# GRU recurrence: the pre-tanh candidate moves from an SBUF buffer to spare PSUM columns, and the DVE waits before the state update are reordered

A Trainium2 kernel in raw Bass, reviewed for correctness before it was run.

## The reference

~~~python
import numpy as np
import jax
import jax.numpy as jnp
def _softmax(x, axis=-1):
    return jax.nn.softmax(x, axis=axis)
def _gelu(x):
    return jax.nn.gelu(x, approximate=True)
def _silu(x):
    return jax.nn.silu(x)
def _sigmoid(x):
    return jax.nn.sigmoid(x)
def _layernorm(x, axis=-1, eps=1e-05):
    m = jnp.mean(x, axis=axis, keepdims=True)
    v = jnp.var(x, axis=axis, keepdims=True)
    return (x - m) / jnp.sqrt(v + eps)
def _scatter_add(tgt, idx, src, axis=0):
    return tgt.at[idx].add(src)
def _segment_sum(src, seg, n):
    return jax.ops.segment_sum(src, seg, n)
kernel_name = 'mk_audio_tower_d1_tok_audfeat256_r4_81ca60'
def setup_inputs(seed: int=0):
    np.random.seed(seed)
    _w = jnp.asarray
    def _rec_inputs():
        import jax
        import jax.numpy as jnp
        _rk = jax.random.key(seed)
        x = 7.22013e-05 + 1.00017 * jax.random.normal(jax.random.fold_in(_rk, 1), (16, 750, 64), jnp.float32)
        return x
    x = _rec_inputs()
    def _L0_tok_setup():
        import jax, jax.numpy as jnp
        import numpy as np
        B, T, D = (8, 1024, 64)
        N_RECUR = 2
        TW = 15
        STRIDE = 2
        key = jax.random.key(seed)
        ks = jax.random.split(key, 8)
        glorot = (2.0 / (D + D)) ** 0.5
        X = jax.random.normal(ks[0], (B, T, D), dtype=jnp.float32)
        W_in = jax.random.normal(ks[1], (N_RECUR, D, D), dtype=jnp.float32) * glorot
        b_in = jax.random.normal(ks[2], (N_RECUR, D), dtype=jnp.float32) * 0.05
        W_out = jax.random.normal(ks[3], (N_RECUR, D, D), dtype=jnp.float32) * glorot
        b_out = jax.random.normal(ks[4], (N_RECUR, D), dtype=jnp.float32) * 0.05
        core_diag = jnp.ones((D,), dtype=jnp.float32)
        conv_filter = jax.random.normal(ks[5], (TW,), dtype=jnp.float32) * (2.0 / (TW + 1)) ** 0.5
        return {'X': X, 'W_in': W_in, 'b_in': b_in, 'W_out': W_out, 'b_out': b_out, 'core_diag': core_diag, 'conv_filter': conv_filter, 'stride': STRIDE}
    _L0_tok_all = _L0_tok_setup()
    _L0_tok_in = {k: v for k, v in _L0_tok_all.items() if k in ('W_in', 'b_in', 'W_out', 'b_out', 'core_diag', 'conv_filter')}
    del _L0_tok_all
    def _L0_attn_setup():
        import jax, jax.numpy as jnp
        import numpy as np
        B, S, D = (32, 512, 64)
        LN_EPS = 1e-05
        def layer_norm(x, g, b):
            mu = jnp.mean(x, axis=-1, keepdims=True)
            var = jnp.mean(jnp.square(x - mu), axis=-1, keepdims=True)
            return (x - mu) * jax.lax.rsqrt(var + LN_EPS) * g + b
        def gru_scan(x, w_ih, w_hh, b_ih, b_hh):
            H = w_hh.shape[1]
            xp = jnp.einsum('bsd,hd->bsh', x, w_ih) + b_ih
            xp = jnp.swapaxes(xp, 0, 1)
            h0 = jnp.zeros((x.shape[0], H), x.dtype)
            def step(h, xt):
                gh = h @ w_hh.T + b_hh
                r = jax.nn.sigmoid(xt[:, :H] + gh[:, :H])
                z = jax.nn.sigmoid(xt[:, H:2 * H] + gh[:, H:2 * H])
                n = jnp.tanh(xt[:, 2 * H:] + r * gh[:, 2 * H:])
                h_new = (1.0 - z) * n + z * h
                return (h_new, h_new)
            _, ys = jax.lax.scan(step, h0, xp)
            return jnp.swapaxes(ys, 0, 1)
        key = jax.random.key(seed)
        ks = jax.random.split(key, 16)
        s = 1.0 / np.sqrt(D)
        u = lambda k, shape: jax.random.uniform(k, shape, jnp.float32, -s, s)
        return {'x': jax.random.normal(ks[0], (B, S, D), jnp.float32), 'ln_g': jnp.ones((D,), jnp.float32), 'ln_b': jnp.zeros((D,), jnp.float32), 'fwd_w_ih': u(ks[1], (3 * D, D)), 'fwd_w_hh': u(ks[2], (3 * D, D)), 'fwd_b_ih': u(ks[3], (3 * D,)), 'fwd_b_hh': u(ks[4], (3 * D,)), 'rev_w_ih': u(ks[5], (3 * D, D)), 'rev_w_hh': u(ks[6], (3 * D, D)), 'rev_b_ih': u(ks[7], (3 * D,)), 'rev_b_hh': u(ks[8], (3 * D,)), 'gate_w': u(ks[9], (D, 2 * D)), 'gate_b': u(ks[10], (D,)), 'out_w': u(ks[11], (D, D)), 'out_b': u(ks[12], (D,))}
    _L0_attn_all = _L0_attn_setup()
    _L0_attn_in = {k: v for k, v in _L0_attn_all.items() if k in ('ln_g', 'ln_b', 'fwd_w_ih', 'fwd_w_hh', 'fwd_b_ih', 'fwd_b_hh', 'rev_w_ih', 'rev_w_hh', 'rev_b_ih', 'rev_b_hh', 'gate_w', 'gate_b', 'out_w', 'out_b')}
    del _L0_attn_all
    def _L0_ffn_setup():
        import jax, jax.numpy as jnp
        import numpy as np
        DIM = 64
        HEADS = 8
        NUM_KEYS = 64
        NUM_KV = NUM_KEYS ** 2
        PK_TOPK = 16
        FINAL_TOPK = 16
        DIM_KEY = DIM // 2
        P = 2
        def _pk(x, Wq_pk, pk_keys):
            b, n, _ = x.shape
            q = (x @ Wq_pk).reshape(b, n, P, HEADS, DIM_KEY).transpose(2, 0, 1, 3, 4)
            sim = jnp.einsum('pbnhd,pkhd->pbnhk', q, pk_keys)
            scores, idx = jax.lax.top_k(sim, PK_TOPK)
            idx0 = idx[0]
            idx1 = idx[1] * NUM_KEYS
            index = (idx0[..., :, None] + idx1[..., None, :]).reshape(b, n, HEADS, PK_TOPK * PK_TOPK)
            score = (scores[0][..., :, None] + scores[1][..., None, :]).reshape(b, n, HEADS, PK_TOPK * PK_TOPK)
            final_scores, pk_idx = jax.lax.top_k(score, FINAL_TOPK)
            final_indices = jnp.take_along_axis(index, pk_idx, axis=-1)
            final_scores = jax.nn.softmax(final_scores, axis=-1)
            return (final_scores, final_indices)
        key = jax.random.key(seed)
        ks = jax.random.split(key, 7)
        b, n = (2, 256)
        std = 0.02
        x = jax.random.normal(ks[0], (b, n, DIM), dtype=jnp.float32)
        Wq_pk = jax.random.normal(ks[1], (DIM, P * HEADS * DIM_KEY), dtype=jnp.float32) * std
        pk_keys = jax.random.normal(ks[2], (P, NUM_KEYS, HEADS, DIM_KEY), dtype=jnp.float32) * std
        Wq = jax.random.normal(ks[3], (DIM, HEADS * DIM), dtype=jnp.float32) * std
        keys_table = jax.random.normal(ks[4], (NUM_KV * HEADS, DIM), dtype=jnp.float32) * std
        values_table = jax.random.normal(ks[5], (NUM_KV * HEADS, DIM), dtype=jnp.float32) * std
        Wo = jax.random.normal(ks[6], (DIM * HEADS, DIM), dtype=jnp.float32) * std
        return {'x': x, 'Wq_pk': Wq_pk, 'pk_keys': pk_keys, 'Wq': Wq, 'keys_table': keys_table, 'values_table': values_table, 'Wo': Wo}
    _L0_ffn_all = _L0_ffn_setup()
    _L0_ffn_in = {k: v for k, v in _L0_ffn_all.items() if k in ('Wq_pk', 'pk_keys', 'Wq', 'keys_table', 'values_table', 'Wo')}
    del _L0_ffn_all
    return {'x': x, 'L0_tok_W_in': _L0_tok_in['W_in'], 'L0_tok_b_in': _L0_tok_in['b_in'], 'L0_tok_W_out': _L0_tok_in['W_out'], 'L0_tok_b_out': _L0_tok_in['b_out'], 'L0_tok_core_diag': _L0_tok_in['core_diag'], 'L0_tok_conv_filter': _L0_tok_in['conv_filter'], 'L0_attn_ln_g': _L0_attn_in['ln_g'], 'L0_attn_ln_b': _L0_attn_in['ln_b'], 'L0_attn_fwd_w_ih': _L0_attn_in['fwd_w_ih'], 'L0_attn_fwd_w_hh': _L0_attn_in['fwd_w_hh'], 'L0_attn_fwd_b_ih': _L0_attn_in['fwd_b_ih'], 'L0_attn_fwd_b_hh': _L0_attn_in['fwd_b_hh'], 'L0_attn_rev_w_ih': _L0_attn_in['rev_w_ih'], 'L0_attn_rev_w_hh': _L0_attn_in['rev_w_hh'], 'L0_attn_rev_b_ih': _L0_attn_in['rev_b_ih'], 'L0_attn_rev_b_hh': _L0_attn_in['rev_b_hh'], 'L0_attn_gate_w': _L0_attn_in['gate_w'], 'L0_attn_gate_b': _L0_attn_in['gate_b'], 'L0_attn_out_w': _L0_attn_in['out_w'], 'L0_attn_out_b': _L0_attn_in['out_b'], 'L0_ffn_Wq_pk': _L0_ffn_in['Wq_pk'], 'L0_ffn_pk_keys': _L0_ffn_in['pk_keys'], 'L0_ffn_Wq': _L0_ffn_in['Wq'], 'L0_ffn_keys_table': _L0_ffn_in['keys_table'], 'L0_ffn_values_table': _L0_ffn_in['values_table'], 'L0_ffn_Wo': _L0_ffn_in['Wo']}
def reference(x, L0_tok_W_in, L0_tok_b_in, L0_tok_W_out, L0_tok_b_out, L0_tok_core_diag, L0_tok_conv_filter, L0_attn_ln_g, L0_attn_ln_b, L0_attn_fwd_w_ih, L0_attn_fwd_w_hh, L0_attn_fwd_b_ih, L0_attn_fwd_b_hh, L0_attn_rev_w_ih, L0_attn_rev_w_hh, L0_attn_rev_b_ih, L0_attn_rev_b_hh, L0_attn_gate_w, L0_attn_gate_b, L0_attn_out_w, L0_attn_out_b, L0_ffn_Wq_pk, L0_ffn_pk_keys, L0_ffn_Wq, L0_ffn_keys_table, L0_ffn_values_table, L0_ffn_Wo):
    import jax
    import jax.numpy as jnp
    def _L0_tok_ref(X, W_in, b_in, W_out, b_out, core_diag, conv_filter, stride):
        import jax, jax.numpy as jnp
        import numpy as np
        B, T, D = (8, 1024, 64)
        N_RECUR = 2
        TW = 15
        STRIDE = 2
        out = X
        for i in range(W_in.shape[0]):
            out = jnp.tanh(out @ W_in[i] + b_in[i])
        out = jnp.abs(core_diag)[None, None, :] * out * out
        n = W_out.shape[0]
        for i in range(n):
            out = jnp.tanh(out @ W_out[n - 1 - i] + b_out[n - 1 - i])
        tw = conv_filter.shape[0]
        pad = tw // 2
        out = jnp.pad(out, ((0, 0), (pad, pad), (0, 0)))
        d = out.shape[-1]
        kernel = jnp.broadcast_to(conv_filter[:, None, None], (tw, 1, d))
        out_pool = jax.lax.conv_general_dilated(out, kernel, window_strides=(stride,), padding='VALID', dimension_numbers=('NWC', 'WIO', 'NWC'), feature_group_count=d)
        return out_pool
    def _L0_attn_ref(x, ln_g, ln_b, fwd_w_ih, fwd_w_hh, fwd_b_ih, fwd_b_hh, rev_w_ih, rev_w_hh, rev_b_ih, rev_b_hh, gate_w, gate_b, out_w, out_b):
        import jax, jax.numpy as jnp
        import numpy as np
        B, S, D = (32, 512, 64)
        LN_EPS = 1e-05
        def layer_norm(x, g, b):
            mu = jnp.mean(x, axis=-1, keepdims=True)
            var = jnp.mean(jnp.square(x - mu), axis=-1, keepdims=True)
            return (x - mu) * jax.lax.rsqrt(var + LN_EPS) * g + b
        def gru_scan(x, w_ih, w_hh, b_ih, b_hh):
            H = w_hh.shape[1]
            xp = jnp.einsum('bsd,hd->bsh', x, w_ih) + b_ih
            xp = jnp.swapaxes(xp, 0, 1)
            h0 = jnp.zeros((x.shape[0], H), x.dtype)
            def step(h, xt):
                gh = h @ w_hh.T + b_hh
                r = jax.nn.sigmoid(xt[:, :H] + gh[:, :H])
                z = jax.nn.sigmoid(xt[:, H:2 * H] + gh[:, H:2 * H])
                n = jnp.tanh(xt[:, 2 * H:] + r * gh[:, 2 * H:])
                h_new = (1.0 - z) * n + z * h
                return (h_new, h_new)
            _, ys = jax.lax.scan(step, h0, xp)
            return jnp.swapaxes(ys, 0, 1)
        residual = x
        xn = layer_norm(x, ln_g, ln_b)
        fwd_out = gru_scan(xn, fwd_w_ih, fwd_w_hh, fwd_b_ih, fwd_b_hh)
        rev_out = gru_scan(xn[:, ::-1], rev_w_ih, rev_w_hh, rev_b_ih, rev_b_hh)[:, ::-1]
        g = jax.nn.sigmoid(jnp.concatenate([fwd_out, rev_out], axis=-1) @ gate_w.T + gate_b)
        combined = g * fwd_out + (1.0 - g) * rev_out
        out = combined @ out_w.T + out_b
        return out + residual
    def _L0_ffn_ref(x, Wq_pk, pk_keys, Wq, keys_table, values_table, Wo):
        import jax, jax.numpy as jnp
        import numpy as np
        DIM = 64
        HEADS = 8
        NUM_KEYS = 64
        NUM_KV = NUM_KEYS ** 2
        PK_TOPK = 16
        FINAL_TOPK = 16
        DIM_KEY = DIM // 2
        P = 2
        def _pk(x, Wq_pk, pk_keys):
            b, n, _ = x.shape
            q = (x @ Wq_pk).reshape(b, n, P, HEADS, DIM_KEY).transpose(2, 0, 1, 3, 4)
            sim = jnp.einsum('pbnhd,pkhd->pbnhk', q, pk_keys)
            scores, idx = jax.lax.top_k(sim, PK_TOPK)
            idx0 = idx[0]
            idx1 = idx[1] * NUM_KEYS
            index = (idx0[..., :, None] + idx1[..., None, :]).reshape(b, n, HEADS, PK_TOPK * PK_TOPK)
            score = (scores[0][..., :, None] + scores[1][..., None, :]).reshape(b, n, HEADS, PK_TOPK * PK_TOPK)
            final_scores, pk_idx = jax.lax.top_k(score, FINAL_TOPK)
            final_indices = jnp.take_along_axis(index, pk_idx, axis=-1)
            final_scores = jax.nn.softmax(final_scores, axis=-1)
            return (final_scores, final_indices)
        b, n, d = x.shape
        q = (x @ Wq).reshape(b, n, HEADS, DIM) * DIM ** (-0.5)
        kv_scores, indices = _pk(x, Wq_pk, pk_keys)
        offsets = jnp.arange(HEADS, dtype=indices.dtype) * NUM_KV
        ind = indices + offsets[None, None, :, None]
        k = jnp.einsum('bnhk,bnhkd->bnhd', kv_scores, keys_table[ind])
        v = jnp.einsum('bnhk,bnhkd->bnhd', kv_scores, values_table[ind])
        sim = jnp.einsum('bihd,bjhd->bhij', q, k)
        neg = -jnp.finfo(sim.dtype).max
        causal = jnp.tril(jnp.ones((n, n), dtype=bool))
        sim = jnp.where(causal, sim, neg)
        attn = jax.nn.softmax(sim, axis=-1)
        out = jnp.einsum('bhij,bjhd->bhid', attn, v)
        out = out.transpose(0, 2, 1, 3).reshape(b, n, HEADS * DIM)
        return out @ Wo
    h = _L0_tok_ref(x, L0_tok_W_in, L0_tok_b_in, L0_tok_W_out, L0_tok_b_out, L0_tok_core_diag, L0_tok_conv_filter, 2)
    h = h + _L0_attn_ref(_layernorm(h, axis=-1), L0_attn_ln_g, L0_attn_ln_b, L0_attn_fwd_w_ih, L0_attn_fwd_w_hh, L0_attn_fwd_b_ih, L0_attn_fwd_b_hh, L0_attn_rev_w_ih, L0_attn_rev_w_hh, L0_attn_rev_b_ih, L0_attn_rev_b_hh, L0_attn_gate_w, L0_attn_gate_b, L0_attn_out_w, L0_attn_out_b)
    h = h + _L0_ffn_ref(_layernorm(h, axis=-1), L0_ffn_Wq_pk, L0_ffn_pk_keys, L0_ffn_Wq, L0_ffn_keys_table, L0_ffn_values_table, L0_ffn_Wo)
    return h
_drawn_inputs = setup_inputs
def setup_inputs(seed=0):
    import zlib
    import numpy as np
    out = dict(_drawn_inputs(seed))
    spreads = {'L0_tok_core_diag': (1.0, 0.2), 'L0_attn_ln_g': (1.0, 0.6), 'L0_attn_ln_b': (0.0, 0.558)}
    factors = {'L0_attn_fwd_w_hh': 2.907,
     'L0_attn_fwd_b_ih': 5.897,
     'L0_attn_fwd_b_hh': 8.0,
     'L0_attn_rev_w_hh': 3.361,
     'L0_attn_rev_b_ih': 4.79,
     'L0_attn_rev_b_hh': 8.0,
     'L0_attn_gate_b': 8.0,
     'L0_ffn_Wq_pk': 8.0,
     'L0_ffn_pk_keys': 8.0,
     'L0_ffn_Wq': 64.0,
     'L0_ffn_keys_table': 64.0,
     'L0_ffn_values_table': 8.0,
     'L0_ffn_Wo': 8.0}
    for name, (base, spread) in spreads.items():
        noise = np.random.default_rng([zlib.crc32(name.encode()), seed]).standard_normal(out[name].shape)
        drawn = base * np.exp(spread * noise) if base else spread * noise
        out[name] = jnp.asarray(drawn.astype(out[name].dtype))
    for name, factor in factors.items():
        out[name] = (out[name] * factor).astype(out[name].dtype)
    return out
~~~

## The kernel before

This version passed the check below.

Parts that the change does not touch are left out, as marked.

~~~python
from contextlib import ExitStack
import numpy as np
import concourse.bass as bass
from concourse import mybir
ALU = mybir.AluOpType
ACT = mybir.ActivationFunctionType
AX_X = mybir.AxisListType.X
F32 = mybir.dt.float32
U32 = mybir.dt.uint32
U16 = mybir.dt.uint16
B, T_IN, D = 16, 750, 64
TAPS, STRIDE = 15, 2
T = (T_IN - 1) // STRIDE + 1
PAD = TAPS // 2
PAIRS = B // 2
H, K, NK = 8, 16, 64
TT = 125
NT = T // TT
BLK = T_IN // TT
EPS = 1e-5
LOWEST = -3.0e38
HIGHEST = 3.0e38
HK = H * K
SEGMENTS = []
# ... lines 25 to 30 left out
CAND = sum(na * nb for _, na, nb in SEGMENTS)
PAIR_ROWS = (TT + 1) // 2
GROUP = 16
RING = 3
NG = -(-PAIR_ROWS // GROUP)
GROUPS = [range(g * GROUP, min((g + 1) * GROUP, PAIR_ROWS)) for g in range(NG)]
GH = 4
DH = H - GH
CHUNKS = NK * NK // 128
HALF = CHUNKS // 2
STEPS = DH * HALF
PIECE = 8
SLOTS = 4
PACE, FIRST_PACED = 3, 48
HEADS = NT * H
LEN = 15
CODE = 2 * K
ROWCODE = GH * NK * NK
FIELDS = [
# ... lines 50 to 52 left out
EARLY = [
# ... lines 54 to 57 left out
HALVES = [("pick", CHUNKS * 128), ("moves", 16 * 128), ("drop", 2 * 128), ("iota_keys", NK * K), ("ident", 128), ("place", 2 * DH * K)]
WIDTH = sum(w for _, w in FIELDS)
EARLY_WIDTH = sum(w for _, w in EARLY)
HALVES_WIDTH = sum(w for _, w in HALVES)
V_BTOK, V_CORE, V_LNG, V_LNB, V_FILT = 0, 4, 5, 6, 7
V_GATEB = V_FILT + TAPS
V_OUTB = V_GATEB + 1
V_EPS = V_OUTB + 1
V_SIGN = V_EPS + 1
# ... lines 67 to 72 left out
def build(nc, x, pack, early, halves, table, dense, minus, out):
    hu = nc.dram_tensor("rows_in", (2, B, D, T), F32).ap()
    with ExitStack() as ctx:
        cst = ctx.enter_context(nc.sbuf_tensor("cst", [128, WIDTH], F32))
        keymat = ctx.enter_context(nc.sbuf_tensor("keymat", [68, 1024], F32))
        ps = ctx.enter_context(nc.psum_tensor("ps", [128, 8, 512], F32))
        col = fields(cst, FIELDS)
        with ExitStack() as until_mix:
            hist = until_mix.enter_context(nc.sbuf_tensor("hist", [128, T, B], F32))
            resall = until_mix.enter_context(nc.sbuf_tensor("resall", [128, PAIRS, T], F32))
            with ExitStack() as until_gru:
                def sb(name, shape):
                    return until_gru.enter_context(nc.sbuf_tensor(name, shape, F32))
# ... lines 86 to 95 left out
def token_mixer(nc, x, packs, csts, col, core, steps, resall, ps):
    vec = col["vecs"]
    with ExitStack() as ctx:
        def sb(name, shape):
            return [ctx.enter_context(nc.sbuf_tensor(f"{name}{u}", shape, F32)) for u in range(2)]
        def sem(name):
            return [ctx.enter_context(nc.semaphore(f"a_{name}{u}")) for u in range(2)]
# ... lines 103 to 114 left out
        s_cst, s_setup = (ctx.enter_context(nc.semaphore(n)) for n in ("a_consts_loaded", "a_setup_done"))
# ... lines 116 to 193 left out
        def _(act):
            act.wait_ge(s_cst, 32)
            nc.scalar.activation(core[:], vec[:, V_CORE:V_CORE + 1], ACT.Abs).then_inc(s_setup, 1)
            with act.Fori(0, PAIRS // 2) as g:
                for k, dst in enumerate((one, two, two)):
                    for u in range(2):
                        act.wait_ge(s_l[u], g * 3 + (k + 1))
                        nc.scalar.activation(dst[u][:, :].rearrange("p (a b) -> p a b", a=2), ps[:, 4 * u + 2:4 * u + 4, 0:T],
                                             ACT.Tanh, bias=vec[:, V_BTOK + k:V_BTOK + k + 1]).then_inc(s_th[u], 1)
                for u in range(2):
                    act.wait_ge(s_l3[u], g + 1)
                    nc.scalar.activation(hin[u][:].rearrange("p (a k) d -> p a (k d)", a=2), ps[0:TT, 4 * u:4 * u + 2, 0:384],
                                         ACT.Tanh).then_inc(s_th[u], 1)
                for v in range(2):
                    for u in range(2):
                        act.wait_ge(s_cen[u], g * 2 + (v + 1))
                        nc.scalar.activation(sq[u][:], cen[u][:], ACT.Square).then_inc(s_csq[u], 1)
                    if v == 1:
                        for u in range(2):
                            act.wait_ge(s_rt[u], g + 1)
                            nc.scalar.copy(resall[:, bass.ds(g * 2 + u, 1), :].rearrange("p o t -> p (o t)"),
                                           ps[:, 4 * u + 3, 0:T]).then_inc(s_re[u], 1)
                    for u in range(2):
                        act.wait_ge(s_var[u], g * 2 + (v + 1))
                        nc.scalar.activation(sd[u][:], sd[u][:], ACT.Sqrt, bias=vec[0:TT, V_EPS:V_EPS + 1],
                                             scale=1 / 64).then_inc(s_sd[u], 1)
                for u in range(2):
                    act.wait_ge(s_nt[u], g + 1)
                    scale, shift = vec[0:64, V_LNG:V_LNG + 1], vec[0:64, V_LNB:V_LNB + 1]
                    nc.scalar.activation(steps[0:64, :, bass.ds(g * 2 + u, 1)], ps[0:64, 4 * u, 0:T].unsqueeze(2), ACT.Identity,
                                         bias=shift, scale=scale)
                    nc.scalar.activation(steps[64:128, :, bass.ds(g * 2 + (u + B), 1)], ps[0:64, 4 * u, 0:T][:, ::-1].unsqueeze(2),
                                         ACT.Identity, bias=shift, scale=scale).then_inc(s_pa[u], 1)
        @block.vector
        def _(dve):
            nc.vector.memset(steps[0:64, :, B:], 0.0)
            nc.vector.memset(steps[64:128, :, 0:B], 0.0)
            dve.wait_ge(s_cst, 32)
            dve.wait_ge(s_setup, 1)
            for u in range(2):
                nc.vector.nop().then_inc(s_pa[u], 1)
                nc.vector.nop().then_inc(s_pd[u], 1)
                nc.vector.nop().then_inc(s_re[u], 1)
            def wide(small):
                return small[:].unsqueeze(2).broadcast_to([TT, 6, 64])
            with dve.Fori(0, PAIRS // 2) as g:
                for u in range(2):
                    dve.wait_ge(s_tr[u], g + 2)
                    nc.vector.tensor_copy(xT[u][:].rearrange("p (a b) -> p a b", a=2), ps[:, 4 * u:4 * u + 2, 0:T]).then_inc(s_xT[u], 1)
                for u in range(2):
                    dve.wait_ge(s_th[u], g * 4 + 2)
                    nc.vector.scalar_tensor_tensor(one[u][:, :], two[u][:, :], core[:], two[u][:, :],
                                                   ALU.mult, ALU.mult).then_inc(s_sq[u], 1)
                for v in range(2):
                    src = [ps[0:TT, 4 * u + 2, 0:384].rearrange("p (a d) -> p a d", d=64) if v == 0 else nrm[u][:] for u in range(2)]
                    for u in range(2):
                        if v == 0:
                            dve.wait_ge(s_cv[u], g + 1)
                        else:
                            dve.wait_ge(s_nrm[u], g + 1)
                        nc.vector.reduce_sum(mean[u][:], src[u], axis=AX_X).then_inc(s_sum[u], 1)
                    for u in range(2):
                        dve.wait_ge(s_sum[u], g * 2 + (v + 1))
                        nc.vector.scalar_tensor_tensor(cen[u][:], wide(mean[u]), -1 / 64, src[u], ALU.mult, ALU.add).then_inc(s_cen[u], 1)
                    if v == 1:
                        for u in range(2):
                            nc.vector.tensor_tensor(res[u][:], ps[0:TT, 4 * u + 2, 0:384].rearrange("p (a d) -> p a d", d=64),
                                                    nrm[u][:], ALU.add).then_inc(s_r[u], 1)
                    for u in range(2):
                        dve.wait_ge(s_csq[u], g * 2 + (v + 1))
                        nc.vector.reduce_sum(sd[u][:], sq[u][:], axis=AX_X).then_inc(s_var[u], 1)
                    for u in range(2):
                        dve.wait_ge(s_sd[u], g * 2 + (v + 1))
                        nc.vector.reciprocal(sd[u][:], sd[u][:]).then_inc(s_rec[u], 1)
                    for u in range(2):
                        dve.wait_ge(s_rec[u], g * 2 + (v + 1))
                        nc.vector.tensor_tensor((nrm, twice)[v][u][:], cen[u][:], wide(sd[u]), ALU.mult).then_inc((s_nrm, s_n2)[v][u], 1)
                for u in range(2):
                    dve.wait_ge(s_nt[u], g + 1)
                    scale, shift = vec[64:128, V_LNG:V_LNG + 1], vec[64:128, V_LNB:V_LNB + 1]
                    nc.vector.tensor_scalar(steps[0:64, :, bass.ds(g * 2 + (u + 8), 1)], ps[64:128, 4 * u, 0:T].unsqueeze(2),
                                            scale, shift, ALU.mult, ALU.add)
                    nc.vector.tensor_scalar(steps[64:128, :, bass.ds(g * 2 + (u + 8 + B), 1)],
                                            ps[64:128, 4 * u, 0:T][:, ::-1].unsqueeze(2), scale, shift,
                                            ALU.mult, ALU.add).then_inc(s_pd[u], 1)
def gru(nc, col, steps, states, ps):
    N = 2 * B
    FIRST = 8
    FILL, BUSY_FILL, IDLE_FILL = 8, 7, 11
    chunks = T // LEN
    assert chunks * LEN == T and chunks % 2 == 1
    with ExitStack() as ctx:
        def sb(name, shape, dt=F32):
            return ctx.enter_context(nc.sbuf_tensor(name, shape, dt))
        def sem(name):
            return ctx.enter_context(nc.semaphore(name))
        BF16 = mybir.dt.bfloat16
        r = sb("zero_r", [64, 2, 2 * N])
        npre = sb("n_before_tanh", [64, 2, 2 * N])
        z = sb("z", [64, 2, N])
        keep = sb("zero_one_minus_z", [64, 2, 2 * N])
        mixed = sb("n_zh", [64, 2, 2 * N])
        after = sb("n_h", [64, 2, 2 * N])
        hmov = sb("h_moving", [128, 2, 2 * N])
        total = sb("bias_sum", [128, 4, 64])
        left = sb("bias_left", [128, 4, 64])
        part = [sb(f"bias_part{i}", [128, 4, 64], BF16) for i in range(3)]
        bias = sb("bias", [128, 4, 64], BF16)
        which = sb("which", [128, LEN, N], BF16)
        s_b, s_set = sem("g_bias_chain"), sem("g_places_zeroed")
        s_r, s_n, s_z = sem("g_r_product"), sem("g_n_product"), sem("g_z_product")
        s_rs, s_zs, s_ns = sem("g_r_sigmoid"), sem("g_z_sigmoid"), sem("g_n_tanh")
        s_pre, s_omz, s_zh = sem("g_n_before_tanh"), sem("g_one_minus_z"), sem("g_zh")
        s_h, s_st = sem("g_state_moving"), sem("g_state")
        s_kept, s_passed = sem("g_state_kept"), sem("g_passed")
        BIAS_LINKS = 11
        wih = [col["wih"][:, g * 64:(g + 1) * 64] for g in range(3)]
        whh = [col["whh"][:, g * 64:(g + 1) * 64] for g in range(3)]
        block = ctx.enter_context(nc.Block())
        def run(eng, step):
            with eng.Fori(0, chunks // 2) as i:
                for q in range(2):
                    for j in range(LEN):
                        step(i * (2 * LEN) + (q * LEN + j), q, j, True)
            for j in range(LEN):
                step((chunks - 1) * LEN + j, 0, j, False)
        def rz(gate, q, j, count=1):
            return ps[0:64, 2 * gate + q, j * N:(j + count) * N]
        def pairs(q, j, count=1):
            bank, at = (4 + 2 * q, j) if j < FIRST else (5 + 2 * q, j - FIRST)
            return ps[0:64, bank, at * 2 * N:(at + count) * 2 * N]
        @block.tensor
        def _(pe):
            def mm(out_, lhsT, rhs, start):
                return nc.tensor.matmul(out_, lhsT, rhs, start=start, stop=True, skip_group_check=True)
            def xs(s, count):
                return steps[:, bass.ds(s, count), :].rearrange("p s b -> p (s b)")
            def inputs(s, q, part):
                if part in (0, 3):
                    mm(rz(part // 3, q, 0, LEN), bias[:, part // 3, :], which[:].rearrange("p s b -> p (s b)"), True)
                elif part in (1, 4):
                    mm(rz(part // 3, q, 0, FIRST), wih[part // 3], xs(s, FIRST), False)
                elif part in (2, 5):
                    mm(rz(part // 3, q, FIRST, LEN - FIRST), wih[part // 3], xs(s + FIRST, LEN - FIRST), False)
                else:
                    at, count = (0, FIRST) if part < 9 else (FIRST, LEN - FIRST)
                    places = pairs(q, at, count)
                    if part in (6, 9):
                        mm(places[:, 0::2], bias[:, 3, :], which[:, 0:count].rearrange("p s b -> p (s b)"), True)
                    elif part in (7, 10):
                        mm(places[:, 1::2], bias[:, 2, :], which[:, 0:count].rearrange("p s b -> p (s b)"), False)
                    else:
                        mm(places[:, 1::2], wih[2], xs(s + at, count), False)
            def step(s, q, j, more):
                h = hmov[:, (q * LEN + j) % 2, 1::2]
                pe.wait_ge(s_h, s + 1)
                mm(rz(0, q, j), whh[0], h, False).then_inc(s_r, 1)
                mm(pairs(q, j)[:, 0::2], whh[2], h, False).then_inc(s_n, 1)
                mm(rz(1, q, j), whh[1], h, False).then_inc(s_z, 1)
                if more and 1 <= j <= 12:
                    inputs(s + (LEN - j), 1 - q, j - 1)
                for _ in range(BUSY_FILL if more and 1 <= j <= 12 else IDLE_FILL):
                    mm(ps[64:128, 1 - q, 0:FILL * N], bias[:, 0, :], which[:, 0:FILL].rearrange("p s b -> p (s b)"), True)
            pe.wait_ge(s_b, BIAS_LINKS)
            for part in range(12):
                inputs(0, 0, part)
            run(pe, step)
        @block.scalar
        def _(act):
            def step(s, q, j, more):
                k = (q * LEN + j) % 2
                act.wait_ge(s_r, s + 1)
                nc.scalar.activation(r[:, k, 1::2], rz(0, q, j), ACT.Sigmoid).then_inc(s_rs, 1)
                act.wait_ge(s_z, s + 1)
                nc.scalar.activation(z[:, k, :], rz(1, q, j), ACT.Sigmoid).then_inc(s_zs, 1)
                act.wait_ge(s_pre, s + 1)
                nc.scalar.activation(mixed[:, k, 0::2], npre[:, k, 1::2], ACT.Tanh).then_inc(s_ns, 1)
            act.wait_ge(s_set, 1)
            run(act, step)
        @block.vector
        def _(dve):
            count = [0]
            def link(ins):
                count[0] += 1
                ins.then_inc(s_b, 1)
                dve.wait_ge(s_b, count[0])
            bih, bhh = (col[w].rearrange("p (g d) -> p g d", g=3) for w in ("bih", "bhh"))
            nc.vector.memset(r[:], 0.0)
            nc.vector.memset(keep[:], 0.0).then_inc(s_set, 1)
            nc.vector.memset(after[:], 0.0).then_inc(s_st, 1)
            nc.vector.memset(hmov[:], 0.0).then_inc(s_h, 1)
            dve.wait_ge(s_set, 1)
            dve.wait_ge(s_st, 1)
            dve.wait_ge(s_h, 1)
            nc.vector.tensor_tensor(total[:, 0:2, :], bih[:, 0:2, :], bhh[:, 0:2, :], ALU.add)
            nc.vector.tensor_copy(total[:, 2, :], bih[:, 2, :])
            link(nc.vector.tensor_copy(total[:, 3, :], bhh[:, 2, :]))
            link(nc.vector.tensor_copy(part[0][:], total[:]))
            link(nc.vector.tensor_tensor(left[:], total[:], part[0][:], ALU.subtract))
            link(nc.vector.tensor_copy(part[1][:], left[:]))
            link(nc.vector.tensor_tensor(left[:], left[:], part[1][:], ALU.subtract))
            link(nc.vector.tensor_copy(part[2][:], left[:]))
            link(nc.vector.memset(bias[:], 0.0))
            for i in range(3):
                link(nc.vector.tensor_copy(bias[32 * i:32 * i + 32], part[i][32 * i:32 * i + 32]))
            link(nc.vector.tensor_copy(which[:], col["dirsel"].unsqueeze(1).broadcast_to([128, LEN, N])))
            assert count[0] == BIAS_LINKS
            def step(s, q, j, more):
                k = (q * LEN + j) % 2
                dve.wait_ge(s_rs, s + 1)
                dve.wait_ge(s_n, s + 1)
                nc.vector.tensor_tensor_scan(npre[:, k, :], r[:, k, :], pairs(q, j), 0.0, ALU.mult, ALU.add).then_inc(s_pre, 1)
                dve.wait_ge(s_zs, s + 1)
                nc.vector.tensor_scalar(keep[:, k, 1::2], z[:, k, :], -1.0, 1.0, ALU.mult, ALU.add).then_inc(s_omz, 1)
                dve.wait_ge(s_st, s + 1)
                nc.vector.tensor_tensor(mixed[:, k, 1::2], z[:, k, :], after[:, 1 - k, 1::2], ALU.mult).then_inc(s_zh, 1)
                dve.wait_ge(s_ns, s + 1)
                dve.wait_ge(s_omz, s + 1)
                dve.wait_ge(s_zh, s + 1)
                nc.vector.tensor_tensor_scan(hmov[0:64, 1 - k, 0:N], keep[:, k, 0:N], mixed[:, k, 0:N], 0.0, ALU.mult, ALU.add)
                nc.vector.tensor_tensor_scan(hmov[64:128, 1 - k, N:], keep[:, k, N:], mixed[:, k, N:], 0.0,
                                             ALU.mult, ALU.add).then_inc(s_h, 1)
                dve.wait_ge(s_kept, s + 1)
                nc.vector.tensor_tensor_scan(after[:, k, :], keep[:, k, :], mixed[:, k, :], 0.0, ALU.mult, ALU.add).then_inc(s_st, 1)
            run(dve, step)
        @block.gpsimd
        def _(pool):
            nc.gpsimd.nop().then_inc(s_kept, 2)
            def step(s, q, j, more):
                k = (q * LEN + j) % 2
                pool.wait_ge(s_st, s + 2)
                pool.sem_inc(s_passed, 1)
                nc.gpsimd.tensor_copy(states[:, bass.ds(s, 1), :].rearrange("p o b -> p (o b)"), after[:, k, 1::2]).then_inc(s_kept, 1)
            run(pool, step)
def turn_and_fold(nc, col, states, hist, keymat, ps):
    with nc.semaphore("b_key_product") as s_mm, nc.semaphore("b_copied") as s_cp, nc.Block() as block:
        @block.tensor
        def _(pe):
            for k in range(4):
                last = nc.tensor.matmul(ps[0:64, k, 0:256], col["wqpkT"][:, k * 64:(k + 1) * 64],
                                        col["keys"][:, k * 256:(k + 1) * 256], start=True, stop=True)
            last.then_inc(s_mm, 1)
        @block.scalar
        def _(act):
            nc.scalar.copy(hist[0:64], states[:, :, 0:B]).then_inc(s_cp, 1)
            act.wait_ge(s_mm, 1)
            nc.scalar.copy(keymat[0:64].rearrange("p (k n) -> p k n", k=4), ps[0:64, 0:4, 0:256]).then_inc(s_cp, 1)
            act.wait_ge(s_cp, 3)
        @block.vector
        def _(dve):
            nc.vector.tensor_copy(hist[64:128], states[:, ::-1, B:]).then_inc(s_cp, 1)
            dve.wait_ge(s_cp, 3)
def mix(nc, col, hist, resall, hu, ps):
    vec = col["vecs"]
    with ExitStack() as ctx:
        def sb(name, shape):
            return ctx.enter_context(nc.sbuf_tensor(name, shape, F32))
        def sem(name):
            return ctx.enter_context(nc.semaphore(name))
        gate = sb("gate", [128, PAIRS, 2, T])
        mixed = sb("mixed", [128, 2, 2, T])
        shift = sb("gate_shift", [128, 1])
        hh = sb("hh", [128, PAIRS, T])
        cen = sb("cen", [128, PAIRS, T])
        uu = sb("uu", [128, PAIRS, T])
        sq = sb("sq", [128, 2, T])
        sd = sb("sd", [128, 2, T])
        s_gp, s_g, s_m, s_sh = (sem(n) for n in ("m_gate_product", "m_gate", "m_mixed", "m_shift_signed"))
        s_op, s_h, s_mp, s_c, s_q = (sem(n) for n in ("m_out_product", "m_h", "m_mean", "m_centred", "m_squared"))
        s_vp, s_sd, s_r, s_u = (sem(n) for n in ("m_variance", "m_deviation", "m_inverted", "m_u"))
        s_st = sem("m_stored")
        block = ctx.enter_context(nc.Block())
        @block.sync
        def _(sp):
            for p in range(PAIRS):
                sp.wait_ge(s_h, p + 1)
                sp.dma_start(hu[0, p], hh[0:64, p, :]).then_inc(s_st, 16)
                sp.dma_start(hu[0, p + PAIRS], hh[64:128, p, :]).then_inc(s_st, 16)
                sp.wait_ge(s_u, p + 1)
                sp.dma_start(hu[1, p], uu[0:64, p, :]).then_inc(s_st, 16)
                sp.dma_start(hu[1, p + PAIRS], uu[64:128, p, :]).then_inc(s_st, 16)
            sp.wait_ge(s_st, 16 * (4 * PAIRS))
        @block.tensor
        def _(pe):
            for i in range(PAIRS + 3):
                if i < PAIRS:
                    if i >= 2:
                        pe.wait_ge(s_g, i - 1)
                    for k in range(2):
                        last = nc.tensor.matmul(ps[:, 2 * (i % 2) + k, 0:T], col["gates"], hist[:, :, i + k * PAIRS], start=True, stop=True)
                    last.then_inc(s_gp, 1)
                if 0 <= i - 1 < PAIRS:
                    p = i - 1
                    pe.wait_ge(s_m, p + 1)
                    if p >= 1:
                        pe.wait_ge(s_h, p)
                    nc.tensor.matmul(ps[:, 4, 0:T], col["outw_lo"], mixed[:, p % 2, 0, :], start=True, stop=False)
                    nc.tensor.matmul(ps[:, 4, 0:T], col["outw_hi"], mixed[:, p % 2, 1, :], start=False, stop=True).then_inc(s_op, 1)
                if 0 <= i - 2 < PAIRS:
                    p = i - 2
                    pe.wait_ge(s_h, p + 1)
                    if p >= 1:
                        pe.wait_ge(s_c, p)
                    nc.tensor.matmul(ps[:, 6, 0:T], col["mean"], hh[:, p, :], start=True, stop=True).then_inc(s_mp, 1)
                if 0 <= i - 3 < PAIRS:
                    p = i - 3
                    pe.wait_ge(s_q, p + 1)
                    if p >= 1:
                        pe.wait_ge(s_sd, p)
                    nc.tensor.matmul(ps[:, 7, 0:T], col["mean"], sq[:, p % 2, :], start=True, stop=True).then_inc(s_vp, 1)
        @block.scalar
        def _(act):
            act.wait_ge(s_sh, 1)
            for i in range(PAIRS + 3):
                if i < PAIRS:
# ... lines 509 to 525 left out
        def _(dve):
            nc.vector.tensor_tensor(shift[:], vec[:, V_GATEB:V_GATEB + 1], vec[:, V_SIGN:V_SIGN + 1], ALU.mult).then_inc(s_sh, 1)
            for i in range(PAIRS + 3):
                if i < PAIRS:
                    dve.wait_ge(s_g, i + 1)
                    if i >= 2:
                        dve.wait_ge(s_op, i - 1)
                    nc.vector.tensor_tensor(mixed[:, i % 2], gate[:, i], hist[:, :, i::PAIRS].rearrange("p t k -> p k t"),
                                            ALU.mult).then_inc(s_m, 1)
                if 0 <= i - 1 < PAIRS:
                    p = i - 1
                    dve.wait_ge(s_op, p + 1)
                    nc.vector.scalar_tensor_tensor(hh[:, p, :], ps[:, 4, 0:T], vec[:, V_OUTB:V_OUTB + 1], resall[:, p, :],
                                                   ALU.add, ALU.add).then_inc(s_h, 1)
                if 0 <= i - 2 < PAIRS:
                    p = i - 2
# ... lines 542 to 544 left out
                if 0 <= i - 3 < PAIRS:
# ... lines 546 to 549 left out
                    dve.wait_ge(s_c, p + 1)
                    nc.vector.tensor_tensor(uu[:, p, :], cen[:, p, :], sd[:, p % 2, :], ALU.mult).then_inc(s_u, 1)
SLICES = [
    ("max_a", 1.1), ("max_b", 1.1), ("where_a", 1.75), ("where_b", 1.45), ("where_c", 1.45),
# ... lines 554 to 561 left out
SHARE = 3.2
ITEMS = [(h, c) for h in (7, 0, 1, 2, 3, 4, 5, 6) for c in range(NT)]
OLD = 5 * NT
SIM_AT = [2 + m * 7 // 3 for m in range(len(ITEMS))]
TURN_AT = [at + 4 for at in SIM_AT]
QUERY_AT = {4: 12, 6: 24, 0: 46, 2: 48}
VALUE_AT = {h: SIM_AT[3 * k] + 1 for k, h in enumerate((7, 0, 1, 2, 3, 4, 5, 6))}
EAT_AT = [u * 56 // (NT * NG) for u in range(NT * NG)]
FLIP_AFTER = 2
AHEAD = 4
PART_AT = {1: 3, 2: 19, 3: 35, 0: 48}
# ... lines 573 to 648 left out
def attention(nc, cst, keymat, halves, table, dense, minus, hu, out, ps):
# ... lines 650 to 658 left out
    with ExitStack() as ctx:
        BF16 = mybir.dt.bfloat16
        def sb(name, shape, dt=F32):
            return ctx.enter_context(nc.sbuf_tensor(name, shape, dt))
        def sem(name):
            return ctx.enter_context(nc.semaphore(name))
# ... lines 665 to 1039 left out
        def _(act):
# ... lines 1041 to 1126 left out
            def softmax(m, kind, n):
                J = (ITEMS[m][1] + 1) * TT
# ... lines 1129 to 1136 left out
            def turn_probs(m, n):
                J = (ITEMS[m][1] + 1) * TT
# ... lines 1139 to 1178 left out
        def _(dve):
# ... lines 1180 to 1190 left out
            nc.vector.tensor_scalar(keycode[:].rearrange("p k a -> p (k a)"), hv["iota_keys"][0:TT], float(CODE), None,
                                    ALU.mult).then_inc(s_fd, 1)
            LINKS = 38
            links = [0]
# ... lines 1195 to 1206 left out
            def front(p, kind, b, f0):
# ... lines 1208 to 1214 left out
                for c in range(NT):
# ... lines 1216 to 1235 left out
                    def add_lists(src, dst, heads, a0, a1):
                        at = 0
                        for a, na, nb in SEGMENTS:
# ... lines 1239 to 1246 left out
                            else:
                                x1 = x1.broadcast_to([TT, heads, na])
                            last = nc.vector.tensor_tensor(o, x0, x1, ALU.add)
                            at += na * nb
                        return last
                    now = {name for name, _ in SLICES if dve_at[name, c] == p}
                    for name, _ in SLICES:
# ... lines 1254 to 1291 left out
                        if name == "lists":
# ... lines 1293 to 1295 left out
                            link(nc.vector.scalar_tensor_tensor(codes[:].rearrange("p s h k -> p s (h k)"),
                                                                sides[:, :, GH:H, :].rearrange("p s h k -> p s (h k)"), float(CODE),
                                                                hv["place"][0:TT].rearrange("p (s k) -> p s k", s=2), ALU.mult, ALU.add))
                            dve.wait_ge(s_fd, f * LINKS + links[0])
                            nc.vector.tensor_tensor(topf[:, 0], topf[:, 0],
                                                    cst["firstkey"][0:TT].rearrange("p (h k) -> p h k", h=GH), ALU.add)
                            link(nc.vector.scalar_tensor_tensor(topf[:, 1], topf[:, 1], float(NK),
                                                                cst["secondkey"][0:TT].unsqueeze(1).broadcast_to([TT, GH, K]),
                                                                ALU.mult, ALU.add))
                        if name == "cand":
                            add_lists(top, cs, H, top[:, 0:H], top[:, H:2 * H])
# ... lines 1307 to 1328 left out
                        if name == "exponents":
                            linked()
                            nc.vector.tensor_tensor(ew[:], fin[:], fin[:, :, 0:1].broadcast_to([TT, H, K]), ALU.subtract).then_inc(s_few, 1)
                            nc.vector.tensor_scalar(posx[:], posi[:], float(ROWCODE), None, ALU.mult)
                            link(nc.vector.tensor_scalar(sel[:], cs[:, GH:H, :], LOWEST, None, ALU.is_equal))
                        if name == "counts":
                            linked()
                            nc.vector.tensor_reduce(more[:, :, 0:2], sel[:, :, 36:42].rearrange("p h (a b) -> p h b a", b=2), AX_X, ALU.add)
                            nc.vector.tensor_reduce(more[:, :, 2:3], sel[:, :, 42:50].unsqueeze(2), AX_X, ALU.add)
                            link(nc.vector.tensor_tensor(sel[:, :, 0:8], sel[:, :, 0:8], sel[:, :, 16:24], ALU.add))
                            for at, width in ((24, 5), (29, 4), (33, 3)):
                                linked()
                                link(nc.vector.tensor_tensor(sel[:, :, 0:width], sel[:, :, 0:width], sel[:, :, at:at + width], ALU.add))
                            linked()
                            link(nc.vector.tensor_tensor(sel[:, :, 0:2], sel[:, :, 0:2], more[:, :, 0:2], ALU.add))
                            linked()
                            link(nc.vector.tensor_tensor(sel[:, :, 0:1], sel[:, :, 0:1], more[:, :, 2:3], ALU.add))
                            linked()
                            link(nc.vector.tensor_tensor(codes[:, 1], codes[:, 1], sel[:, :, 0:K], ALU.subtract))
# ... lines 1348 to 1358 left out
                        if name == "found":
                            linked()
                            pairs = miss4[:].rearrange("p h s k a -> p (h s k) a")
                            link(nc.vector.tensor_tensor(pairs[:, :, 0:2], pairs[:, :, 0:2], pairs[:, :, 2:4], ALU.min))
                            linked()
                            if not is_first(f, 1):
                                dve.wait_ge(s_rk, f)
                            nc.vector.tensor_tensor(found[:].rearrange("p h s k -> p (h s k)").unsqueeze(2), pairs[:, :, 0:1], pairs[:, :, 1:2],
                                                    ALU.min).then_inc(s_eq, 1)
                        if name == "weights":
                            dve.wait_ge(s_fexp, f + 1)
                            nc.vector.tensor_reduce(esum[:], ew[:], AX_X, ALU.add).then_inc(s_es, 1)
                            dve.wait_ge(s_es, f + 1)
                            link(nc.vector.reciprocal(einv[:], esum[:, 0:GH]))
                            linked()
                            link(nc.vector.tensor_tensor(ewd[:], ew[:, 0:GH, :].unsqueeze(1).broadcast_to([TT, 2, GH, K]),
                                                         einv[:].unsqueeze(1).unsqueeze(3).broadcast_to([TT, 2, GH, K]), ALU.mult))
                        if name[:5] == "away_":
                            h = 2 * int(name[5])
# ... lines 1378 to 1385 left out
                        if name == "ready":
# ... lines 1387 to 1389 left out
                            assert links[0] == LINKS, links[0]
                            nc.vector.tensor_tensor(mz[:, 64:68], fin[:, GH:H, 0], lnz[:], ALU.add).then_inc(s_fi, 1)
                    if dve_at["turned", c] == p:
                        dve.wait_ge(s_um, f + 1)
# ... lines 1394 to 1398 left out
                        for lo, at in ((0, 256), (64, 256 + last)):
                            done = nc.vector.tensor_tensor(
                                wmat[lo:lo + 64, c, 1:, 0:8], ps[lo:lo + 64, 6, at:at + PAIR_ROWS].unsqueeze(2).broadcast_to([64, PAIR_ROWS, 8]),
                                cst["mask8"][lo:lo + 64].unsqueeze(1).broadcast_to([64, PAIR_ROWS, 8]), ALU.mult)
                        done.then_inc(s_empty[1], 1)
            def weight(n, p):
                dve.wait_ge(s_D, n * STEPS + (p + 1))
                dve.wait_ge(s_ex, n * STEPS + (p + 1))
                nc.vector.scalar_tensor_tensor(w[:, p % 2, :, :], ps[:, 2:4, 0:T], float(K), ex[:, p % 2, :, :],
                                               ALU.is_lt, ALU.mult).then_inc(s_w, 1)
            def mask(m, kind, n):
                c = ITEMS[m][1]
                J = (c + 1) * TT
# ... lines 1412 to 1415 left out
                nc.vector.tensor_tensor_reduce(sm[:, m % 2, 0:J], ps[0:TT, 5, 0:J], cst["causal"][0:TT, T - c * TT:T + TT],
                                               1.0, HIGHEST, ALU.add, ALU.min, mx[:, 0, m:m + 1]).then_inc(s_empty[0], 1)
            def invert(m, n):
                dve.wait_ge(s_e, count(n, m) + 1)
# ... lines 1420 to 1434 left out
def kernel(**inputs):
# ... lines 1436 to 1444 left out
    args = [nc.dram_tensor(name, a.shape, mybir.dt.from_np(a.dtype), kind="ExternalInput").ap()
            for name, a in arrays.items()]
    result = nc.dram_tensor("out_dram", (B, T, D), F32, kind="ExternalOutput").ap()
# ... lines 1448 to 1450 left out
def pack_constants(inputs):
# ... lines 1452 to 1493 left out
    f["lastbias"] = low(np.tile(w["tok_b_out"][0], 6)[None])
# ... lines 1495 to 1538 left out
    g = {"drop": drop.reshape(128, 2 * 128), "pick": pick.reshape(128, CHUNKS * 128), "moves": moves.reshape(128, 16 * 128),
         "iota_keys": np.broadcast_to(np.repeat(np.arange(NK, dtype=np.float32), K), (128, NK * K)),
         "ident": np.eye(128, dtype=np.float32),
         "place": np.broadcast_to(np.concatenate([np.tile(np.arange(K), DH), np.full(DH * K, K)]).astype(np.float32), (128, 2 * DH * K))}
# ... lines 1543 to 1552 left out
~~~

## The change

The recurrence is bound by the latency of its chain, and ScalarE sits closer to PSUM than to SBUF. The scan that forms the candidate before its tanh therefore writes to PSUM, into the 64 columns that banks 5 and 7 leave unused after their seven steps of pairs. The step's parity picks the bank, which keeps the old double buffering, and the SBUF tile `n_before_tanh` goes away. The wait on the tanh becomes the last of the three waits before the new state, so that the two usually satisfied earlier are already behind it.

~~~diff
--- before.py
+++ after.py
@@ -288,9 +288,8 @@
         def sem(name):
             return ctx.enter_context(nc.semaphore(name))
         BF16 = mybir.dt.bfloat16
         r = sb("zero_r", [64, 2, 2 * N])
-        npre = sb("n_before_tanh", [64, 2, 2 * N])
         z = sb("z", [64, 2, N])
         keep = sb("zero_one_minus_z", [64, 2, 2 * N])
         mixed = sb("n_zh", [64, 2, 2 * N])
         after = sb("n_h", [64, 2, 2 * N])
@@ -318,8 +317,10 @@
             for j in range(LEN):
                 step((chunks - 1) * LEN + j, 0, j, False)
         def rz(gate, q, j, count=1):
             return ps[0:64, 2 * gate + q, j * N:(j + count) * N]
+        def before_tanh(k):
+            return ps[0:64, 5 + 2 * k, (LEN - FIRST) * 2 * N:(LEN - FIRST + 1) * 2 * N]
         def pairs(q, j, count=1):
             bank, at = (4 + 2 * q, j) if j < FIRST else (5 + 2 * q, j - FIRST)
             return ps[0:64, bank, at * 2 * N:(at + count) * 2 * N]
         @block.tensor
@@ -366,9 +367,9 @@
                 nc.scalar.activation(r[:, k, 1::2], rz(0, q, j), ACT.Sigmoid).then_inc(s_rs, 1)
                 act.wait_ge(s_z, s + 1)
                 nc.scalar.activation(z[:, k, :], rz(1, q, j), ACT.Sigmoid).then_inc(s_zs, 1)
                 act.wait_ge(s_pre, s + 1)
-                nc.scalar.activation(mixed[:, k, 0::2], npre[:, k, 1::2], ACT.Tanh).then_inc(s_ns, 1)
+                nc.scalar.activation(mixed[:, k, 0::2], before_tanh(k)[:, 1::2], ACT.Tanh).then_inc(s_ns, 1)
             act.wait_ge(s_set, 1)
             run(act, step)
         @block.vector
         def _(dve):
@@ -401,16 +402,16 @@
             def step(s, q, j, more):
                 k = (q * LEN + j) % 2
                 dve.wait_ge(s_rs, s + 1)
                 dve.wait_ge(s_n, s + 1)
-                nc.vector.tensor_tensor_scan(npre[:, k, :], r[:, k, :], pairs(q, j), 0.0, ALU.mult, ALU.add).then_inc(s_pre, 1)
+                nc.vector.tensor_tensor_scan(before_tanh(k), r[:, k, :], pairs(q, j), 0.0, ALU.mult, ALU.add).then_inc(s_pre, 1)
                 dve.wait_ge(s_zs, s + 1)
                 nc.vector.tensor_scalar(keep[:, k, 1::2], z[:, k, :], -1.0, 1.0, ALU.mult, ALU.add).then_inc(s_omz, 1)
                 dve.wait_ge(s_st, s + 1)
                 nc.vector.tensor_tensor(mixed[:, k, 1::2], z[:, k, :], after[:, 1 - k, 1::2], ALU.mult).then_inc(s_zh, 1)
-                dve.wait_ge(s_ns, s + 1)
                 dve.wait_ge(s_omz, s + 1)
                 dve.wait_ge(s_zh, s + 1)
+                dve.wait_ge(s_ns, s + 1)
                 nc.vector.tensor_tensor_scan(hmov[0:64, 1 - k, 0:N], keep[:, k, 0:N], mixed[:, k, 0:N], 0.0, ALU.mult, ALU.add)
                 nc.vector.tensor_tensor_scan(hmov[64:128, 1 - k, N:], keep[:, k, N:], mixed[:, k, N:], 0.0,
                                              ALU.mult, ALU.add).then_inc(s_h, 1)
                 dve.wait_ge(s_kept, s + 1)
~~~

## The check

The check is the build for the chip, then a run in the instruction-level simulator with its race detector on. The run must end, and the outputs must be finite and agree with the reference within bounds. The ways it can end:

A. it passes
B. a data race: two accesses to the same memory (SBUF, PSUM or DRAM) that nothing orders, a PSUM bank conflict among them
C. a semaphore race: a wait that different increments can meet, or an increment or clear that is not ordered with a wait and can change what the wait sees
D. deadlock or hang: instructions wait on each other for ever, whether the build finds the cycle, the simulator stops, or the run times out
E. NaN or inf turns up in an output or on the way
F. wrong values: finite, but they differ from the reference by more than the check allows
G. a read of memory that was never written or still holds another tile's data, or an access out of bounds
H. the build refuses the kernel: no space, an operand or instruction that the hardware rules do not allow, or a check of the builder such as low-precision accumulation
I. the chip stops the program with an error

## The review, before the run

**Place and size.** `N` is 32, so one slot of pairs is 64 columns. `LEN - FIRST` is 7, and `before_tanh(k)` covers columns 448 to 511 of bank 5 (`k`=0) or bank 7 (`k`=1). `pairs(q, j)` for `j` from 8 to 14 uses columns 0 to 447 of bank `5 + 2 * q`. The addresses are disjoint and inside the bank.

**Operand rules.** The scan reads `r` from SBUF and one tensor from PSUM, and writes fp32 to PSUM. Everything starts at partition 0. The hardware allows this.

**Written before read.** The scan fills all 64 columns, and ACT reads `[:, 1::2]` of them after `act.wait_ge(s_pre, s + 1)`. A matmul with `start=True` in that bank clears status bits, not data. No uninitialised read results.

**DVE against ACT.** The scan of step s+2 reuses the columns of step s. DVE has by then passed `dve.wait_ge(s_ns, s + 1)` of step s, so the tanh has read them. Between `s_pre` and `s_ns`, DVE touches only SBUF (`keep`, `mixed`). The z sigmoid reads bank 2 or 3. This is safe.

**Semaphores.** Each of `s_pre`, `s_ns`, `s_omz` and `s_zh` still gets one increment per step against a wait of `s + 1`. All three waits still precede the `hmov` scans, so their new order changes nothing. No cycle appears.

**Recurrent matmuls of PE.** At step s+1 they follow `pe.wait_ge(s_h, s + 1 + 1)`, which comes after the tanh of step s. The `n` matmul into bank 5 or 7 is therefore ordered with the new accesses. The fill matmuls go to bank 0 or 1, partitions 64 to 127.

**Input matmuls of PE, the doubtful place.** During steps 1 to 12 of a chunk, PE runs `inputs(s + (LEN - j), 1 - q, j - 1)` for the next chunk. Parts 9, 10 and 11 write `pairs(1 - q, FIRST, ...)`, which is bank 7 when `q`=0 and bank 5 when `q`=1, at `j` = 10, 11 and 12. The old code was safe because DVE and ACT touched only the banks of the current `q` while PE filled those of `1 - q`. The new bank follows `k = (q * LEN + j) % 2`, not `q`:

- `q`=0, `j`=10 and 12: `k`=0, bank 5, while PE writes bank 7. Fine.
- `q`=0, `j`=11: `k`=1, bank 7, while PE writes part 10 to bank 7.
- `q`=1, `j`=10 and 12: `k`=1, bank 7, while PE writes bank 5. Fine.
- `q`=1, `j`=11: `k`=(15+11)%2=0, bank 5, while PE writes part 10 to bank 5.

For `j`=11, PE issues part 10 after the r, n and z matmuls, and it carries no increment. The DVE scan waits only for `s_rs` and `s_n`, both of which can be met while part 10 has yet to run. ACT's tanh follows through `s_pre` and `s_z`, which do not cover part 10 either. The next edge from PE that covers part 10 is `s_r` of step 12.

The scan's write and the tanh's read are thus unordered with a PE write to the same bank and the same partitions 0 to 63. There are 25 chunks and the last has no inputs, so this happens 24 times.

The columns differ, but the Trainium skill's page "PSUM — Partial Sum Buffer" says that two engines on one bank and 32-partition quadrant collide even at disjoint columns. It asks for ordering by bank, not by address.

Parts 9 and 11 are ordered. Part 9 follows the tanh of step 9 through `s_h`, and `s_n` of step 13 covers part 11.

**Numerics.** The arithmetic is unchanged and the value stays fp32. If the detector compared addresses only, the values would be right and the check would pass. Bank 5 or 7 at `j`=11 deserves the least trust.

Chances: A 0.16, B 0.77, C 0.01, D 0.01, E 0.01, F 0.01, G 0.01, H 0.01, I 0.01.
Forecast: B

## The result

The version failed with a data race.

~~~text
PsumBankConflict: PSUM bank conflict (core 0): DVE WRITE(ps) and the earlier PE WRITE(ps) both use PSUM bank 7, partitions 0-31, and nothing orders them: the earlier instruction is PE instruction #428 and engine DVE is only synchronized with PE instructions through #426. Two engines may not access one 2048-byte PSUM bank within the same 32-partition quadrant at the same time, reads included and whether or not their bytes overlap (here partitions 0-63 on PE and 0-63 on DVE): the bank is one single-ported RAM per partition and the hardware does not arbitrate. On trn2 the NEFF runs to completion and NRT reports TRAINIUM_NC_ERROR_TYPE_PSUM_COLLISION (NRT_EXEC_COMPLETED_WITH_ERR, code 1004), a colliding read can return corrupted data and a colliding Activation or DVE write is mostly dropped; measured for every pairing of a PE write, an Activation read or write and a DVE read or write in one block, clean across quadrants and across banks. Order the two with a semaphore wait, or put them on different banks. (neuron-cc's scheduler fences such pairs, in a pass concourse does not run; Tile serializes the accesses to each PSUM bank.)
Prior Instruction I-644 :  PE Matmult out=[dt.float32@ps_set+3585:[[4096, 64], [2, 224]]] in=[dt.bfloat16@which_set:[[480, 128], [1, 224]], dt.bfloat16@bias_set+128:[[256, 128], [1, 64]]] start_tensor_calc=False stop_tensor_calc=True tile_size=(128, 64) tile_position=(0, 0) 
Current Instruction I-1718 : DVE TensorScalarPtr wait:S[g_n_product]>=R[DVE_tmp_1714] out=[dt.float32@ps_set+4032:[[4096, 64], [1, 64]]] in=[dt.float32@zero_r_set+64:[[128, 64], [1, 64]], 0, dt.float32@ps_set+2752:[[4096, 64], [1, 64]]] op0=AluOpType.mult reverse0=False op1=AluOpType.add reverse1=False apply_transpose=False is_tensor_scalar_addr=False is_scalar_tensor_tensor=True is_tensor_tensor_scan=True negate_second_output=False  update:S[g_n_before_tanh]++1
~~~

## The repair

A later version passed the same check. Against the failing version:

~~~diff
--- before.py
+++ after.py
@@ -313,19 +313,19 @@
             with eng.Fori(0, chunks // 2) as i:
                 for q in range(2):
                     for j in range(LEN):
                         step(i * (2 * LEN) + (q * LEN + j), q, j, True)
             for j in range(LEN):
                 step((chunks - 1) * LEN + j, 0, j, False)
         def rz(gate, q, j, count=1):
             return ps[0:64, 2 * gate + q, j * N:(j + count) * N]
         def before_tanh(k):
-            return ps[0:64, 5 + 2 * k, (LEN - FIRST) * 2 * N:(LEN - FIRST + 1) * 2 * N]
+            return ps[64:128, 2 + k, 0:2 * N]
         def pairs(q, j, count=1):
             bank, at = (4 + 2 * q, j) if j < FIRST else (5 + 2 * q, j - FIRST)
             return ps[0:64, bank, at * 2 * N:(at + count) * 2 * N]
         @block.tensor
         def _(pe):
             def mm(out_, lhsT, rhs, start):
                 return nc.tensor.matmul(out_, lhsT, rhs, start=start, stop=True, skip_group_check=True)
             def xs(s, count):
                 return steps[:, bass.ds(s, count), :].rearrange("p s b -> p (s b)")
~~~

## Why

**The fault.** `before_tanh(k)` picks its bank by step parity: `ps[0:64, 5 + 2 * k, ...]` is bank 5 or 7, with `k = (q * LEN + j) % 2`. PE preloads the next chunk by chunk parity, through `inputs(s + (LEN - j), 1 - q, j - 1)`. Parts 9 to 11 of that preload write `pairs(1 - q, FIRST, ...)`, which is bank 7 while `q` is 0. The two choices of bank follow different indices, and nothing keeps them apart, so they can meet.

**Decoding the message.** The PE instruction writes at `ps_set+3585` with step 2 and count 224.
- 3585 is 7*512 + 1, so it is bank 7 at `places[:, 1::2]`. The count is 7 steps of 32 columns.
- Its stationary operand is `bias_set+128`, which is `bias[:, 2, :]`. That makes it part 10, issued at `j` = 11 with `q` = 0.

The DVE instruction is the candidate scan.
- It writes at 4032 = 7*512 + 448, the spare columns of bank 7.
- It reads `zero_r_set+64`, so `k` = 1.
- It also reads 2752 = 5*512 + 3*64, which is `pairs(0, 11)`.

Both belong to the step with `q` = 0 and `j` = 11. Which trip of the `Fori` it was, the message does not say.

**The order of events.** In this step PE issues the r, n and z matmuls with increments, then part 10 with none. The scan passes once `s_rs` and `s_n` reach `s + 1`, and neither covers a matmul issued after n. The message says DVE is synchronized through PE #426 and that the write is #428. That spacing fits n, z, part 10, although the message does not name #426.

The bytes are disjoint: part 10 writes odd columns 1 to 447 and the scan writes 448 to 511. The rule is per bank and quadrant, so the pair still conflicts.

By the same arithmetic `q` = 1, `j` = 11 meets in bank 5, and ACT's tanh read is as unordered as the scan. The message shows neither (not run).

**The repair.** One line does it: `return ps[64:128, 2 + k, 0:2 * N]`. Banks 2 and 3 are otherwise used in this block only through `rz(1, q, ...)`, on partitions 0 to 63. That covers the z preloads, the z matmul and the z sigmoid's read.

The fill matmuls do write partitions 64 to 127, but in bank `1 - q`, which is 0 or 1. So quadrants 2 and 3 of banks 2 and 3 belong to the scan and the tanh alone. `s_pre` orders the scan before the tanh. `s_ns` orders the tanh before the columns are used again.

This is a cure and does not merely silence the check. No wait was added. The candidate's columns no longer share a bank and quadrant with any PE write in this block, a case the message itself calls clean. The repaired version passed.

**Lines with nothing to do with it.** The move of `dve.wait_ge(s_ns, s + 1)` behind the other two waits stays in the passing version. So do the removal of `npre` and the use of PSUM for the value. Only the location was wrong.

**Not settled.** Whether the move to PSUM gains any time is not shown. Nor is whether the failing version's values would have been right without the conflict check.

## On a chip

Yes, when the two accesses overlap in time: the Trainium skill's page "PSUM — Partial Sum Buffer" reports that such a pair raises `PSUM_COLLISION` with status 1004, that a colliding VectorE write is mostly dropped and that colliding reads return wrong data. A lost candidate would enter the recurrent state and spread to every later step. This rests on that page and the tool message; how often the two would overlap in this kernel was not run.

## The review in hindsight

The forecast was right, and so were the place and the mechanism. The deciding step was to set the two indices side by side: "The new bank follows `k = (q * LEN + j) % 2`, not `q`". The review then tabulated `j` = 10, 11 and 12 for both values of `q`. The line "`q`=0, `j`=11: `k`=1, bank 7, while PE writes part 10 to bank 7" is the pair in the tool message, which decodes to exactly those numbers.

The second needed step was to ask what covers part 10. The review noted that it carries no increment and is issued after the n matmul that `s_n` signals. It also took the rule by bank and quadrant rather than by address, so the disjoint columns did not count as safety. The 0.16 left on a pass went to the possibility that the detector compares addresses only. The tool message closes that.

No real flaw is visible. The claims about bank 5 at `q` = 1 and about ACT's tanh remain unconfirmed, because the message reports one conflict only.

## What to carry to other kernels

When a buffer moves from SBUF into spare PSUM columns, list every access to that bank and 32-partition quadrant, because free columns in a shared bank are not free space. Where two rotations choose the bank, such as step parity for one engine and chunk parity for another, tabulate both over a full period and look for the trips where they agree, neighbouring trips that nothing orders included. A semaphore increment on one matmul does not cover matmuls issued after it, so check what orders an unsignalled preload behind it, such as a wait on a later matmul's increment, or whether it can use another bank or quadrant.
